# A change to a kernel

A Trainium2 kernel in raw Bass. Each change is traced through the code before it is run; then its result is given, and at the end why.

## The inputs

From the reference program:

~~~python
kernel_name = 'mk_seq_preln_d2_jaxref_r8_7814f9'
~~~

The reference program's inputs, by name, type and shape:

~~~text
L0_attn_x: float32 [8, 512, 128]
L0_attn_w: float32 [384, 128]
L0_attn_w_out: float32 [128, 128]
L0_ffn_router_w: float32 [8, 128]
L0_ffn_w1: float32 [8, 128, 512]
L0_ffn_b1: float32 [8, 512]
L0_ffn_w2: float32 [8, 512, 128]
L0_ffn_b2: float32 [8, 128]
L1_attn_w_attn: float32 [128, 144]
L1_attn_w_proj: float32 [128, 128]
L1_ffn_w_freq_real: float32 [128, 128]
L1_ffn_w_freq_imag: float32 [128, 128]
L1_ffn_bias: float32 [128]
~~~

## The kernel

This version passes the check below. Parts that the changes do not touch are left out, as marked.

~~~python
from contextlib import ExitStack
import concourse.bass as bass
from concourse import mybir
F32 = mybir.dt.float32
BF16 = mybir.dt.bfloat16
U32 = mybir.dt.uint32
I32 = mybir.dt.int32
ALU = mybir.AluOpType
ACT = mybir.ActivationFunctionType
AX = mybir.AxisListType
P = 128
HEADS = 16
# ... lines 13 to 16 left out
class Signal:
    START = 1
    def __init__(self, sem, per, step=1):
        self.sem, self.per, self.step = sem, per, step
    def at(self, turn, nth):
        return turn * (self.per * self.step) + (nth * self.step + self.START)
    def total(self, raised):
        return raised + self.START
def build(nc, x_in, w_qkv, w_out, router_w, w1, b1, w2, b2, w_attn, w_proj, wf_re, wf_im, f_bias,
          consts, out, layout):
    B, T, D = x_in.shape
    E, _, H = w1.shape
    NT = T // P
    L = D // HEADS
    CAP = max(1, int(T * 2.0 / E) + 1)
    HC = H // P
    SCALE = float(L) ** -0.5
    BE = B * E
# ... lines 35 to 37 left out
    NQ = HEADS // 4
    QB = 3
    with ExitStack() as ctx:
# ... lines 41 to 51 left out
        x_sb = sb("x_sb", [P, B, NT, D])
# ... lines 53 to 68 left out
        preset = sb("preset", [P, 16])
# ... lines 70 to 79 left out
        fb_sb = sb("fb_sb", [P, D])
# ... lines 81 to 86 left out
        st6 = sb("st6", [P, 2, NT, 6])
        mv = sb("mv", [P, B, NT, 2])
        sd = sb("sd", [P, B, NT])
        rstd = sb("rstd", [P, B, NT])
        shift1 = sb("shift1", [P, B, NT])
        xln = sb("xln", [P, NT, D])
# ... lines 93 to 112 left out
        s_shift = signal("ln1_shift")
# ... lines 114 to 122 left out
        def x_loads(sp, i):
            for b in range(i * B // 2, (i + 1) * B // 2):
                sp.dma_start(x_sb[:, b], x_in[b].rearrange("(k p) d -> p k d", p=P)).then_inc(s_x[i].sem, 16)
        def prep_sync(sp):
            x_loads(sp, 0)
            sp.dma_start(cst[:, :], consts).then_inc(s_c.sem, 16)
            x_loads(sp, 1)
# ... lines 130 to 133 left out
            ):
                sp.dma_start(dst, src).then_inc(s_we.sem, 16)
            sp.dma_start(b2rep[:, :, :], b2.rearrange("(a e) d -> a e d", a=1).broadcast_to([P, E, D])).then_inc(s_we.sem, 16)
        def prep_act(q):
            for dst, src in (
# ... lines 139 to 147 left out
                (fb_sb[:, :], f_bias.rearrange("(a d) -> a d", a=1).broadcast_to([P, D])),
# ... lines 149 to 173 left out
        def prep_dve(dve):
# ... lines 175 to 185 left out
            nc.vector.tensor_scalar(m_sb[:, :], bank[5][:, 0:D], 1.0 / D, None, ALU.mult).then_inc(s_prep_v.sem, 1)
# ... lines 187 to 192 left out
        def act_preset(act, func):
            n = next(preset_column)
            nc.scalar.activation(preset[:, n:n + 1], ident[:, 0:1], func)
        ln_ve, ln_sd, ln_rstd = signal("ln_var_eps"), signal("ln_std"), signal("ln_rstd")
        class LayerNorm:
            def __init__(self, tag, nth):
                self.nth = nth
                self.six = signal(f"{tag}_bn_stats")
                self.mv = signal(f"{tag}_mean_var")
# ... lines 202 to 208 stand in the diff
                    for k in range(NT):
                        ins = nc.vector.bn_stats(st6[:, r, k, :], x_sb[:, first + r, k, :])
                ins.then_inc(self.six.sem, 1)
# ... lines 212 to 218 stand in the diff
                self.dve_inverse(dve)
            def dve_var_eps(self, dve, turns):
                dve.wait_ge(self.mv.sem, self.mv.total(turns))
                nc.vector.tensor_scalar(sd[:, :, :], mv[:, :, :, 1], EPS, None, ALU.add).then_inc(self.ve.sem, 1)
            def dve_inverse(self, dve):
                dve.wait_ge(self.sd.sem, self.sd.total(self.nth))
                nc.vector.reciprocal(rstd[:, :, :], sd[:, :, :]).then_inc(self.rstd.sem, 1)
                dve.wait_ge(self.rstd.sem, self.rstd.total(self.nth))
            def act_std(self, act):
                act_preset(act, ACT.Sqrt)
                act.wait_ge(self.ve.sem, self.ve.total(self.nth))
                nc.scalar.activation(sd[:, :, :], sd[:, :, :], ACT.Sqrt).then_inc(self.sd.sem, 1)
        ln1, ln2, ln3, ln4 = (LayerNorm(f"ln{n}", n) for n in range(1, 5))
        A = lambda name, per=1: signal("lin_" + name, per)
        a_xln, a_xTp, a_xT = A("xln", NT), A("xT_psum"), A("xT")
# ... lines 234 to 267 left out
        def dve_lin_qsum(dve, b):
            dve.wait_ge(a_qe.sem, a_qe.at(b, 1))
            dve.wait_ge(a_den.sem, a_den.at(b, 0))
            nc.vector.tensor_reduce(qsum[:, :], by_head(qe[:, :, :]), AX.X, ALU.add).then_inc(a_qsum.sem, 1)
        def dve_lin_den(dve, b):
# ... lines 273 to 275 left out
            nc.vector.tensor_tensor(by_head(den[:, :, :]), psN[:, :].rearrange("p (kh l) -> p kh l", l=L),
                                    qsum[:, :].unsqueeze(2).broadcast_to([P, NT * HEADS, L]),
                                    ALU.mult).then_inc(a_den.sem, 1)
            dve.wait_ge(a_den.sem, a_den.at(b, 1))
            nc.vector.reciprocal(den[:, :, :], den[:, :, :]).then_inc(a_rden.sem, 1)
        def dve_lin_prod(dve, b, k):
# ... lines 282 to 284 left out
            nc.vector.tensor_tensor(
                prod[:, k % 2, :].rearrange("p (h m l) -> p h m l", l=L, m=L),
                wide[:, :].rearrange("p (h m l) -> p h m l", l=L, m=L),
                qs[:, k, :].rearrange("p (h l) -> p h l", l=L).unsqueeze(2).broadcast_to([P, HEADS, L, L]), ALU.mult).then_inc(a_prod.sem, 1)
        def dve_lin_reduce(dve, b, k):
# ... lines 290 to 292 left out
            nc.vector.tensor_reduce(
                y_in[:, k, :], prod[:, k % 2, :].rearrange("p (hm l) -> p hm l", l=L), AX.X, ALU.add).then_inc(a_red.sem, 1)
        def dve_lin_state(dve, b):
            dve.wait_ge(a_stp.sem, a_stp.at(b, 1))
            dve.wait_ge(a_yTp.sem, a_yTp.at(b, 0))
            nc.vector.tensor_tensor(state[:, :, :], psS[:, 0:(NT - 1) * D].rearrange("p (k d) -> p k d", d=D),
                                    blockdiag.unsqueeze(1).broadcast_to([P, NT - 1, D]), ALU.mult).then_inc(a_st.sem, 1)
        def dve_lin_residual(dve, b):
            dve.wait_ge(a_o.sem, a_o.at(b, 1))
            nc.vector.tensor_tensor(x_sb[:, b, :, :], x_sb[:, b, :, :],
                                    psN[:, :].rearrange("p (k d) -> p k d", d=D), ALU.add).then_inc(a_x.sem, 1)
        def dve_lin_logits(dve, b):
            dve.wait_ge(a_lgp.sem, a_lgp.at(b, 1))
            dve.wait_ge(a_lr.sem, a_lr.at(b, 1))
            nc.vector.tensor_tensor(lg[:, b], lg[:, b], psR.rearrange("p (k e) -> p k e", e=E), ALU.add).then_inc(a_lg.sem, 1)
        def dve_lin_stats(dve, b):
            dve.wait_ge(a_x.sem, a_x.at(b, 1))
            ln2.dve_sequences(dve, b)
# ... lines 311 to 346 left out
        def act_lin_xln(act, b):
            act.wait_ge(a_xTp.sem, a_xTp.at(b, 0))
            for k in range(NT):
                nc.scalar.activation(xln[:, k, :], x_sb[:, b, k, :], ACT.Identity, bias=shift1[:, b, k:k + 1],
                                     scale=rstd[:, b, k:k + 1]).then_inc(a_xln.sem, 1)
# ... lines 352 to 355 left out
        def act_lin_kx_qv(act, b, par, k, first=False):
            act.wait_ge(a_qkv.sem, a_qkv.at(b, k + 1))
            if k == 0 and not first:
# ... lines 359 to 363 left out
            nc.scalar.activation(kx[:, par, k, :], psq[:, 0:D], ACT.Exp, scale=SCALE).then_inc(a_kx.sem, 1)
            nc.scalar.activation(qv[:, par, k, :], psq[:, D:3 * D + E], ACT.Copy).then_inc(a_qv.sem, 1)
        def act_lin_qe(act, b):
            act.wait_ge(a_qc.sem, a_qc.at(b, 1))
            act.wait_ge(a_qs.sem, a_qs.at(b, 0))
            nc.scalar.activation(qe[:, :, :], q_sh[:, :, :], ACT.Exp, scale=SCALE).then_inc(a_qe.sem, 1)
# ... lines 370 to 389 left out
        def lin_act(act):
            act.wait_ge(s_shift.sem, s_shift.total(1))
            act_lin_xln(act, 0)
            act_lin_xT(act, 0)
            for k in range(NT):
                act_lin_kx_qv(act, 0, 0, k, first=True)
# ... lines 396 to 399 left out
            with nc.scalar.Fori(1, B // 2 - 1) as i:
# ... lines 401 to 405 left out
        def pool_lin_keys(pool, b, par):
            pool.wait_ge(a_kx.sem, a_kx.at(b, NT))
            waits_end(pool)
            nc.gpsimd.tensor_scalar(kx[:, par], kx[:, par], 1e-6, None, ALU.add).then_inc(a_kxe.sem, 1)
        def pool_lin_shift(pool, b, par):
# ... lines 411 to 413 left out
            nc.gpsimd.tensor_tensor(q_sh[:, :, :].rearrange("p k (h l) -> p k h l", l=L), queries(par),
                                    qmax[:, :].rearrange("p (k h) -> p k h", h=HEADS).unsqueeze(3)
                                    .broadcast_to([P, NT, HEADS, L]), ALU.subtract).then_inc(a_qc.sem, 1)
        def pool_lin_logits(pool, b, par):
            pool.wait_ge(a_qv.sem, a_qv.at(b, NT))
            waits_end(pool)
            nc.gpsimd.tensor_tensor(lg[:, b], qv[:, par, :, 2 * D:2 * D + E],
                                    sd[:, b, :].unsqueeze(2).broadcast_to([P, NT, E]), ALU.mult).then_inc(a_lr.sem, 1)
        def pool_lin_qs(pool, b):
# ... lines 423 to 425 left out
            nc.gpsimd.tensor_tensor(qs[:, :, :], qe[:, :, :], den[:, :, :], ALU.mult).then_inc(a_qs.sem, 1)
        def pool_lin_outer(pool, b, par, k, first=False):
# ... lines 428 to 431 left out
            elif not first:
                pool.wait_ge(a_cum.sem, a_cum.at(b - 1, NT + k - 1))
            shape = [P, HEADS, L, L]
            nc.gpsimd.tensor_tensor(
                kv[:, k % 2, :].rearrange("p (h m l) -> p h m l", l=L, m=L),
                kx[:, par, k, :].rearrange("p (h l) -> p h l", l=L).unsqueeze(2).broadcast_to(shape),
                values(par, k).rearrange("p (h m) -> p h m", m=L).unsqueeze(3).broadcast_to(shape),
                ALU.mult).then_inc(a_kv.sem, 1)
# ... lines 440 to 450 left out
        def lin_pool(pool):
# ... lines 452 to 454 left out
            pool_lin_outer(pool, 0, 0, 0, first=True)
            pool_lin_outer(pool, 0, 0, 1, first=True)
            with nc.gpsimd.Fori(0, B // 2 - 1) as i:
# ... lines 458 to 461 left out
        def pe_lin_xT(pe, b, first=False):
            pe.wait_ge(a_xln.sem, a_xln.at(b, NT))
            if not first:
                pe.wait_ge(a_qsT.sem, a_qsT.at(b - 1, 0))
            for k in range(NT):
                ins = nc.tensor.transpose(psT[:, k * P:(k + 1) * P], xln[:, k, :], ident)
# ... lines 468 to 476 left out
        def pe_lin_key_sums(pe, b, par, first=False):
            pe.wait_ge(a_kxe.sem, a_kxe.at(b, 1))
            if not first:
# ... lines 480 to 550 left out
        def lin_pe(pe):
            pe_lin_xT(pe, 0, first=True)
            for k in range(NT):
                pe_lin_qkv(pe, 0, k)
            pe_lin_key_sums(pe, 0, 0, first=True)
# ... lines 556 to 558 left out
            with nc.tensor.Fori(1, B // 2 - 1) as i:
# ... lines 560 to 566 left out
        r_xln = R("xln", NT)
# ... lines 568 to 587 left out
        first = scratch("first", [P, BE])
# ... lines 589 to 606 left out
        def route_dve(dve):
            nc.vector.scalar_tensor_tensor(out=shift1[:, :, :], in0=mv[:, :, :, 0], scalar=-1.0, in1=rstd[:, :, :],
                                           op0=ALU.mult, op1=ALU.mult).then_inc(s_shift.sem, 1)
            rows = lg[:, :, :, :].rearrange("p b k e -> p (b k) e")
            spread = lambda t: t.unsqueeze(2).broadcast_to([P, B * NT, E])
            dve.wait_ge(a_lg.sem, a_lg.total(B))
            nc.vector.tensor_tensor(rows, rows, spread(rstd[:, :, :].rearrange("p b k -> p (b k)")),
                                    ALU.mult).then_inc(r_soft.sem, 1)
# ... lines 615 to 617 left out
            nc.vector.tensor_tensor(rows, rows, spread(rmax[:, :]), ALU.subtract).then_inc(r_soft.sem, 1)
            dve.wait_ge(r_exp.sem, r_exp.total(1))
            nc.vector.tensor_reduce(rmax[:, :], rows, AX.X, ALU.add).then_inc(r_soft.sem, 1)
# ... lines 621 to 623 left out
            for j in range(NT // 2):
                nc.vector.tensor_tensor(sc[:, j].rearrange("p a b e -> p b a e"), lg[:, :, j::NT // 2, :],
                                        rmax[:, :].rearrange("p (b k) -> p b k", k=NT)[:, :, j::NT // 2].unsqueeze(3)
                                        .broadcast_to([P, B, 2, E]), ALU.mult).then_inc(r_soft.sem, 1)
# ... lines 628 to 641 left out
            for rows, take in ((slice(0, BE), slice(0, P)), (slice(BE, P), slice(P, 0, -1))):
                nc.vector.tensor_copy(lists[rows, 0, :], slot_v[rows, take])
                ins = nc.vector.tensor_scalar(lists[rows, 1, :], slot_t[rows, take], half_base[rows, :], None, ALU.add)
            ins.then_inc(r_row.sem, 1)
            nc.vector.tensor_copy(ends[:, :, 0], slot_v[:, 0:P + 1:P])
            nc.vector.tensor_scalar(ends[:, :, 1], slot_t[:, 0:P + 1:P], half_base[:, :], None, ALU.add).then_inc(r_row.sem, 1)
# ... lines 648 to 653 left out
            nc.vector.tensor_tensor(first[:, :], val_a, flat, ALU.is_ge).then_inc(r_merge.sem, 1)
            nc.vector.tensor_tensor(apart[:, :], row_a, row_f[:, :], ALU.subtract).then_inc(r_merge.sem, 1)
            dve.wait_ge(r_merge.sem, r_merge.total(4))
            nc.vector.tensor_tensor(apart[:, :], apart[:, :], first[:, :], ALU.mult).then_inc(r_merge.sem, 1)
            dve.wait_ge(r_merge.sem, r_merge.total(5))
            nc.vector.tensor_tensor(row_f[:, :], apart[:, :], row_f[:, :], ALU.add).then_inc(r_merge.sem, 1)
# ... lines 660 to 662 left out
            nc.vector.tensor_tensor(slot_tok[:, :], row_f[:, :], row_base, ALU.subtract).then_inc(r_slotT.sem, 1)
# ... lines 664 to 669 left out
            nc.vector.tensor_tensor(l_apart[:, :], at[:, 1:2], l_row[:, :], ALU.subtract).then_inc(r_lmerge.sem, 1)
            dve.wait_ge(r_lmerge.sem, r_lmerge.total(4))
            nc.vector.tensor_tensor(last_v[:, :], last_v[:, :], at[:, 0:1], ALU.max).then_inc(r_lmerge.sem, 1)
            nc.vector.tensor_tensor(l_apart[:, :], l_apart[:, :], l_first[:, :], ALU.mult).then_inc(r_lmerge.sem, 1)
            dve.wait_ge(r_lmerge.sem, r_lmerge.total(6))
            nc.vector.tensor_tensor(l_row[:, :], l_apart[:, :], l_row[:, :], ALU.add).then_inc(r_lmerge.sem, 1)
            dve.wait_ge(r_lmerge.sem, r_lmerge.total(7))
            nc.vector.tensor_copy(last_u[:, :], l_row[:, :]).then_inc(r_lastu.sem, 1)
            nc.vector.tensor_tensor(last_t[:, :], l_row[:, :], half_base[0:BE, :], ALU.subtract).then_inc(r_lmerge.sem, 1)
# ... lines 679 to 682 left out
            nc.vector.tensor_scalar(rest_l[:, :], tokens_f[0:BE, :], last_t[:, 0:1], last_v[:, 0:1],
                                    ALU.is_equal, ALU.mult).then_inc(r_last.sem, 1)
# ... lines 685 to 687 left out
        def act_route_xln(act, b, k):
            nc.scalar.activation(rx[:, b, k, :], x_sb[:, b, k, :], ACT.Identity, bias=shift1[:, b, k:k + 1],
                                 scale=rstd[:, b, k:k + 1]).then_inc(r_xln.sem, 1)
        def route_act(act):
            act_preset(act, ACT.Exp)
            act.wait_ge(s_shift.sem, s_shift.total(2))
# ... lines 694 to 696 left out
            nc.scalar.activation(lg[:, :, :, :], lg[:, :, :, :], ACT.Exp).then_inc(r_exp.sem, 1)
# ... lines 698 to 700 left out
            act_preset(act, ACT.Gelu)
# ... lines 702 to 715 left out
        def route_sync(sp):
            for b in range(B):
                sp.wait_ge(r_xln.sem, r_xln.total((b + 1) * NT))
                sp.dma_start(of_sequence(xln_dram, b), rx[:, b]).then_inc(r_xd, 16)
# ... lines 720 to 725 stand in the diff
        m_g = [[count(f"gathered_{par}{half}") for half in range(2)] for par in range(2)]
        m_xgp, m_xg, m_hp, m_h = count("xT_psum"), count("xT"), count("hidden_psum"), count("hidden")
        m_yp, m_y, m_pl = count("y_psum"), count("y_gated"), count("places")
        m_full, m_taken, m_restp = count("side_bank_filled"), count("side_bank_emptied"), count("rest_psum")
        m_sc = {b: count(f"scattered_{b}") for b in BY_DMA}
        m_back = {b: count(f"x_back_{b}") for b in BY_DMA}
        m_done = count("x_updated")
# ... lines 733 to 742 left out
        place = scratch("place", [P, len(BY_PE), T])
        psX, psH, psYe = (bank[0], bank[1]), (wide[:, 0:512], wide[:, 512:1024], bank[5]), (bank[2], bank[7])
        side = bank[6]
        rest_bank = (bank[0], bank[1], bank[5], wide[:, 0:512], wide[:, 512:1024])
        PHASES = 2 * E
        LAST_XT, LAST_HIDDEN, LAST_OUTPUT, LAST_T, REST = 0, 1, 2, 3, 4
        fill_no = {}
        def note_fill(key):
            fill_no[key] = len(fill_no) + 1
        for e in range(E):
            for b in BY_PE if e else ():
                note_fill(("scatter", e - 1, b))
            if e in (LAST_XT, LAST_HIDDEN, LAST_OUTPUT, LAST_T):
                note_fill(("last", e))
            for b in BY_PE if e == REST else ():
                note_fill(("rest", b))
        for b in BY_PE:
            note_fill(("scatter", E - 1, b))
        def moe_sync(sp):
            for b in BY_DMA:
                sp.wait_ge(a_x.sem, a_x.total(B))
                sp.dma_start(of_sequence(x_dram, b), x_sb[:, b]).then_inc(m_xw, 16)
            for b in BY_DMA:
                sp.wait_ge(m_sc[b], 16 * E)
                sp.dma_start(x_sb[:, b], of_sequence(x_dram, b)).then_inc(m_back[b], 16)
# ... lines 768 to 771 left out
        def pool_moe_scatter(pool, e, b):
            if e:
                pool.wait_ge(m_sc[b], 16 * e)
            nc.gpsimd.indirect_dma_start(
                out=x_dram, out_offset=bass.IndirectOffsetOnAxis(ap=row_u[:, b * E + e:b * E + e + 1], axis=0),
                in_=yg[:, e % 2, b, :], in_offset=None, compute_op=ALU.add).then_inc(m_sc[b], 16)
# ... lines 778 to 783 left out
        def moe_pool(pool):
# ... lines 785 to 792 left out
            pool.wait_ge(m_xw, 16 * len(BY_DMA))
            for p in range(PHASES):
# ... lines 795 to 798 left out
                for b in range(half * G, half * G + G):
                    if b in BY_DMA:
# ... lines 801 to 804 left out
        def dve_moe_gated(dve, e, half):
# ... lines 806 to 809 left out
            if e >= 2:
                for b in seqs:
                    if b in BY_DMA:
                        dve.wait_ge(m_sc[b], 16 * (e - 1))
                    else:
                        dve.wait_ge(m_full, fill_no["scatter", e - 2, b])
            seqs = slice(seqs[0], seqs[-1] + 1)
            nc.vector.tensor_tensor(yg[:, e % 2, seqs, :], psYe[half][:, :].rearrange("p (b d) -> p b d", d=D),
                                    b2rep[:, e, :].unsqueeze(1).broadcast_to([P, G, D]), ALU.add).then_inc(m_yb, 1)
            dve.wait_ge(m_yb, 2 * e + half + 1)
            nc.vector.tensor_tensor(yg[:, e % 2, seqs, :], yg[:, e % 2, seqs, :],
                                    gate[:, seqs, e].unsqueeze(2).broadcast_to([P, G, D]), ALU.mult).then_inc(m_y, 1)
        def dve_moe_place(dve, e, j):
            b = BY_PE[j]
            if e == 0:
                dve.wait_ge(r_slotT.sem, r_slotT.total(3))
            else:
                dve.wait_ge(m_full, fill_no["scatter", e - 1, b])
            nc.vector.tensor_scalar(place[:, j, :], tokens_f[:, :], slot_tok[:, b * E + e:b * E + e + 1],
                                    None, ALU.is_equal).then_inc(m_pl, 1)
        def dve_moe_add(dve, key, b):
            dve.wait_ge(m_full, fill_no[key])
            nc.vector.tensor_tensor(x_sb[:, b], x_sb[:, b], side[:, :].rearrange("p (k d) -> p k d", d=D),
                                    ALU.add).then_inc(m_taken, 1)
        def dve_moe_last(dve, stage_no):
            by_seq = seqmask[0:BE, :].unsqueeze(2).broadcast_to([BE, B, D])
            dve.wait_ge(m_full, fill_no["last", stage_no])
            if stage_no == LAST_XT:
                nc.vector.tensor_copy(xlT[:, :], side[:, 0:BE]).then_inc(m_taken, 1)
            elif stage_no == LAST_HIDDEN:
                nc.vector.tensor_tensor(
                    hl_in[:, :, :, :].rearrange("p e c b -> p (e c) b"),
                    side[:, 0:E * HC * B].rearrange("p (n b) -> p n b", b=B),
                    b1T[:, :].unsqueeze(2).broadcast_to([P, E * HC, B]), ALU.add).then_inc(m_taken, 1)
            elif stage_no == LAST_OUTPUT:
                nc.vector.tensor_tensor(ylT[:, :, :].rearrange("p b e -> p e b"),
                                        side[:, 0:BE].rearrange("p (e b) -> p e b", b=B),
                                        b2T[:, :].unsqueeze(2).broadcast_to([P, E, B]), ALU.add).then_inc(m_taken, 1)
# ... lines 848 to 853 stand in the diff
            for p in range(PHASES):
                e, half = divmod(p, 2)
                if p + 2 < PHASES:
                    dve_moe_xT(dve, e + 1, half)
                if half == 0 and e:
                    for b in BY_PE:
                        dve_moe_add(dve, ("scatter", e - 1, b), b)
                if half == 1:
                    for j in range(len(BY_PE)):
                        dve_moe_place(dve, e, j)
                    if ("last", e) in fill_no:
                        dve_moe_last(dve, e)
# ... lines 866 to 885 stand in the diff
                for c in range(HC):
                    act.wait_ge(m_hp, HC * q + c + 1)
                    if q >= 2:
                        act.wait_ge(m_yp, q - 1)
                    nc.scalar.activation(hT[:, half, c, :], psH[(HC * q + c) % 3], ACT.Gelu,
                                         bias=b1T[:, e * HC + c:e * HC + c + 1]).then_inc(m_h, 1)
                    if q == 2 * LAST_HIDDEN + 3 and c == 0:
                        act.wait_ge(m_taken, fill_no["last", LAST_HIDDEN])
# ... lines 894 to 919 left out
        def pe_moe_scatter(pe, e, b):
            pe.wait_ge(m_y, 2 * e + b // G + 1)
            pe.wait_ge(m_pl, len(BY_PE) * e + BY_PE.index(b) + 1)
            pe.wait_ge(m_taken, fill_no["scatter", e, b] - 1)
            for k in range(NT):
                ins = nc.tensor.matmul(side[:, k * D:(k + 1) * D], place[:, BY_PE.index(b), k * P:(k + 1) * P],
                                       yg[:, e % 2, b, :], start=True, stop=True)
            ins.then_inc(m_full, 1)
        def pe_moe_last(pe, stage_no, i):
            if fill_no["last", stage_no] > 1:
                pe.wait_ge(m_taken, fill_no["last", stage_no] - 1)
# ... lines 931 to 956 left out
        def pe_moe_rest_of_dma(pe, j):
# ... lines 958 to 961 left out
            pe_moe_rest(pe, BY_DMA[j], rest_bank[j]).then_inc(m_restp, 1)
        def pe_moe_side(pe, e, half, i):
            if half == 0 and e and i:
                pe_moe_scatter(pe, e - 1, BY_PE[i - 1])
            if half == 1 and ("last", e) in fill_no:
                pe_moe_last(pe, e, i)
            if half == 1 and e == REST and i:
                if i == 1:
                    pe.wait_ge(r_last.sem, r_last.total(1))
                b = BY_PE[i - 1]
                pe.wait_ge(m_taken, fill_no["rest", b] - 1)
# ... lines 973 to 976 left out
        def moe_pe(pe):
# ... lines 978 to 992 left out
            for b in BY_PE:
                pe_moe_scatter(pe, E - 1, b)
        Q = lambda name, per=1, step=1: signal("mqa_" + name, per, step)
        q_init = Q("buffers_set")
        q_xln, q_xTp, q_xT, q_qp = Q("xln", NT), Q("xT_psum"), Q("xT"), Q("q_psum")
# ... lines 998 to 1002 left out
        f_c, f_xln, f_xTp, f_xT, f_yp, f_b, f_x, f_out = (
            F("centered"), F("xln"), F("xT_psum"), F("xT"), F("y_psum"), F("biased"), F("x_updated"), F("stored", 1, 16))
# ... lines 1005 to 1009 left out
        NM = len(max_units)
        PER_QUAD = NM // NQ
# ... lines 1012 to 1037 left out
        fx = scratch("fx", [P, 2, NT, D])
# ... lines 1039 to 1042 left out
        psA, psM2, psE, psO = bank[0], (bank[1], bank[2]), (wide, wide2), bank[7]
# ... lines 1044 to 1055 left out
        for s in (*range(SHIFT_STEP, STEPS), *range(SHIFT_STEP)):
# ... lines 1057 to 1059 left out
            for spot in PLACES:
                n = 0 if spot not in spots else IN_STEP[s] // len(spots) + (spots.index(spot) < IN_STEP[s] % len(spots))
# ... lines 1062 to 1072 left out
        AFTER_TAIL = max_in[RESIDUAL_STEP, "A"].start
        LAST_BEFORE_XT = max(u for u in range(AFTER_TAIL) if unit_bank[u] == 0)
        IN_LAST_TURN = B - 1
        SQRT_STEP = RESIDUAL_STEP + 1
# ... lines 1077 to 1107 stand in the diff
            if j >= 2:
                act.wait_ge(f_yp.sem, f_yp.at(j - 2, 1))
            nc.scalar.activation(fxT[:, j % 2, :], psFT[:, :], ACT.Copy).then_inc(f_xT.sem, 1)
        def pe_filter_xT(pe, j):
# ... lines 1112 to 1114 left out
            for k in range(NT):
                ins = nc.tensor.transpose(psFT[:, k * P:(k + 1) * P], fx[:, j % 2, k, :], ident)
            ins.then_inc(f_xTp.sem, 1)
        def pe_filter_product(pe, j):
            pe.wait_ge(f_xT.sem, f_xT.at(j, 1))
            if j == IN_LAST_TURN:
                pe.wait_ge(q_x.sem, q_x.at(j, 1))
            elif j >= 2:
                pe.wait_ge(f_x.sem, f_x.at(j - 2, 1))
            else:
                pe.wait_ge(q_x.sem, q_x.at(B - 2, 1))
            for k in range(NT):
                ins = nc.tensor.matmul(psFY[j % 2][:, k * D:(k + 1) * D], fxT[:, j % 2, k * P:(k + 1) * P], m_sb[:, :],
                                       start=True, stop=True)
            ins.then_inc(f_yp.sem, 1)
        def fill_k_slots(ops, n):
            return ops(kx3[:, :, :, n, :], kp[:, n].unsqueeze(2).broadcast_to([P, NT, PARTS, L]))
        def split(dve, sig, b, whole, rest, parts, ops=range(2 * PARTS - 1)):
            for n in ops:
# ... lines 1134 to 1138 left out
                else:
                    nc.vector.tensor_tensor(rest, whole if n == 1 else rest, part, ALU.subtract).then_inc(sig.sem, 1)
        def dve_k_parts(dve, b, ops=range(5)):
            dve.wait_ge(q_kv.sem, q_kv.at(b, 1))
            dve.wait_ge(q_kx.sem, q_kx.at(b, 0))
            split(dve, q_kpart, b, kv2[:, :, 0:L], k_rest[:, :, :], [kp[:, n] for n in range(PARTS)], ops)
        def dve_k_slots(dve, b):
            dve.wait_ge(q_kpart.sem, q_kpart.at(b, 5))
            dve.wait_ge(q_kTp.sem, q_kTp.at(b, 0))
            for n in range(PARTS):
                fill_k_slots(nc.vector.tensor_copy, n).then_inc(q_kx.sem, 1)
        def dve_q_parts(dve, b, ops=range(1, 5)):
            split(dve, q_qpart, b, psA[:, :], q_rest[:, :], [qp[:, n] for n in range(PARTS)], ops)
# ... lines 1152 to 1161 left out
        def dve_max(dve, b, units, bank_of):
            for n in units:
                k, h, nh = max_units[n]
                w = P * (k + 1)
                if n == 0:
                    dve.wait_ge(q_mpart.sem, q_mpart.at(b, 0))
                dve.wait_ge(q_smp.sem, q_smp.at(b, n + 1))
                if n >= 4:
                    dve.wait_ge(q_mx.sem, q_mx.at(b, n - 3))
                elif b:
                    dve.wait_ge(q_mx.sem, q_mx.at(b - 1, NM - 3 + n))
                for hh in range(nh):
                    at = slice(hh * w, hh * w + w)
                    ins = nc.vector.tensor_tensor_reduce(
                        out=masked[:, n % 4, at], in0=bank_of(n)[:, at], in1=mask_qk[:, T - w:T], scale=1.0, scalar=LEAST,
                        op0=ALU.add, op1=ALU.max, accum_out=mx[:, k, h + hh:h + hh + 1])
                ins.then_inc(q_mx.sem, 1)
        bank_in_turn = lambda n: bank[unit_bank[n]]
        bank_at_start = lambda n: psM4[n % len(psM4)]
        def dve_shift(dve, b):
            dve.wait_ge(q_mx.sem, q_mx.at(b, NM))
            nc.vector.tensor_scalar(mx[:, :, :], mx[:, :, :], -1.0, None, ALU.mult).then_inc(q_neg.sem, 1)
# ... lines 1184 to 1190 left out
        def dve_divide(dve, b, k):
            dve.wait_ge(q_oTp.sem, q_oTp.at(b, k + 1))
            ps = psM2[k % 2][:, :].rearrange("p (h c) -> p h c", c=32)
            nc.vector.reciprocal(rd[:, k % 2, :], ps[:, :, L]).then_inc(q_rd.sem, 1)
            dve.wait_ge(q_rd.sem, q_rd.at(b, k + 1))
            dve.wait_ge(q_yTp.sem, q_yTp.at(b, 0))
            nc.vector.tensor_tensor(y2[:, k, :].rearrange("p (h l) -> p h l", l=L), ps[:, :, 0:L],
                                    rd[:, k % 2, :].unsqueeze(2).broadcast_to([P, HEADS, L]),
# ... lines 1199 to 1209 stand in the diff
                    if tail and s == RESIDUAL_STEP and place == "C":
                        dve_residual(dve, b - 1)
                    if middle and s == SHIFT_STEP and place == "A":
                        dve_shift(dve, b + 1)
                    if middle and s == SHIFT_STEP + 1 and place == "A":
                        dve_shift_T(dve, b + 1)
                    if middle and s < SHIFT_STEP:
                        dve_max(dve, b + 1, max_in[s, place], bank_in_turn)
                    elif front and s >= SHIFT_STEP:
                        dve_max(dve, b + 2, max_in[s, place], bank_in_turn)
# ... lines 1220 to 1225 left out
                        dve_stats(dve, b - 1)
                    if front and s in Q_SPLIT_STEPS and place in "AC":
                        dve_q_parts(dve, b + 2, (2 * Q_SPLIT_STEPS.index(s) + "AC".index(place) + 1,))
                    if front and s == K_SPLIT_STEP:
# ... lines 1230 to 1253 stand in the diff
            dve_max(dve, 0, range(2 * PER_QUAD, NM), bank_at_start)
            dve_shift(dve, 0)
            dve_shift_T(dve, 0)
# ... lines 1257 to 1264 stand in the diff
                dve_filter_residual(dve, j - 2)
                dve_filter_xln(dve, j)
            for j in range(IN_LAST_TURN - 2, IN_LAST_TURN):
                dve_filter_residual(dve, j)
            for k in range(NT):
                dve_divide(dve, B - 1, k)
# ... lines 1271 to 1278 stand in the diff
            pool.wait_ge(q_p.sem, q_p.at(b, n + 1))
            waits_end(pool)
            nc.gpsimd.affine_select(out=pexp[:, n % 4, :, 0:P], in_=pexp[:, n % 4, :, 0:P],
                                    pattern=[[0, 2], [1, P]], compare_op=ALU.is_ge, fill=0.0, base=0,
                                    channel_multiplier=-1).then_inc(q_pc.sem, 1)
        def mqa_pool(pool):
            with nc.gpsimd.Fori(0, B) as b:
                for n in range(NX):
                    pool_causal(pool, b, n)
# ... lines 1288 to 1294 stand in the diff
            act.wait_ge(q_kvp.sem, q_kvp.at(b, 0))
            nc.scalar.activation(xT[:, :], psA[:, :], ACT.Copy).then_inc(q_xT.sem, 1)
        def act_q_first_part(act, b):
# ... lines 1298 to 1312 left out
        def act_exp(act, b, step, halves=(0, 1)):
            w = T - P * (step % NT)
            for n in (2 * step + half for half in halves):
                act.wait_ge(q_sp.sem, q_sp.at(b, n + 1))
                act.wait_ge(q_av.sem, q_av.at(b, step - 1 if b or step else 0))
                nc.scalar.activation(pexp[:, n % 4, :, 0:w],
                                     psE[n % 2][:, :].rearrange("p (h t) -> p h t", h=2)[:, :, 0:w],
                                     ACT.Exp, scale=SCALE).then_inc(q_p.sem, 1)
# ... lines 1321 to 1324 left out
        def act_yT(act, b):
            act.wait_ge(q_yTp.sem, q_yTp.at(b, 1))
            act.wait_ge(q_prp.sem, q_prp.at(b, 0))
            nc.scalar.activation(y2T[:, :], psM2[0][:, :], ACT.Copy).then_inc(q_yT.sem, 1)
        def act_turn(act, b, tail=True, front=True):
            for s in range(STEPS):
# ... lines 1331 to 1334 left out
                        act_exp(act, b, s + 1, (half,))
                    elif b + 1 < B:
                        act_exp(act, b + 1, 0, (half,))
# ... lines 1338 to 1344 stand in the diff
                if front and s in XLN_STEPS:
                    i = XLN_STEPS.index(s)
                    act_xln(act, b + 2, (2 * i, 2 * i + 1))
# ... lines 1348 to 1350 left out
                    act_q_first_part(act, b + 2)
                if front and s == KV_STEP:
                    act_kv(act, b + 2)
# ... lines 1354 to 1362 stand in the diff
            act.wait_ge(s_zero.sem, s_zero.total(2))
            for b in range(2):
                if b:
                    act_kv(act, 1)
                act.wait_ge(q_kTp.sem, q_kTp.at(b, 1))
                nc.scalar.activation(kTm[0:QR, b, :], psA[:, :].bitcast(BF16)[0:QR, 0:T], ACT.Copy).then_inc(q_kTm.sem, 1)
# ... lines 1369 to 1380 stand in the diff
                sp.wait_ge(q_sp.sem, q_sp.at(b - QB, NX))
            for n in range(PARTS):
                sp.wait_ge(q_qpart.sem, q_qpart.at(b, 2 * n + 1))
                for j in range(PARTS):
                    row = (n * PARTS + j) * L
                    sp.dma_start(qT[row:row + L, b % QB, :, :], qp[:, n, :]).then_inc(q_row.sem, 16)
        def sp_shift_rows(sp, b):
            sp.wait_ge(q_mT.sem, q_mT.at(b, 1))
            sp.dma_start(qT[QR:QR + PARTS, b % QB, :, :], mT[:, :]).then_inc(q_mrow.sem, 16)
        def mqa_sync(sp):
            sp.wait_ge(s_zero.sem, s_zero.total(2))
            for b in range(2):
                sp_q_rows(sp, b)
            sp_shift_rows(sp, 0)
            for b in range(B - 1):
                if b + 2 < B:
                    sp_q_rows(sp, b + 2)
                sp_shift_rows(sp, b + 1)
        def pe_xT(pe, b, first=False):
            pe.wait_ge(q_xln.sem, q_xln.at(b, NT))
            if not first:
# ... lines 1402 to 1404 left out
            for k in range(NT):
                ins = nc.tensor.transpose(psA[:, k * P:(k + 1) * P], xln[:, k, :], ident)
# ... lines 1407 to 1490 left out
        def pe_back(pe, b, k):
# ... lines 1492 to 1494 left out
            elif b == B - 1:
                pe.wait_ge(f_x.sem, f_x.at(IN_LAST_TURN - 1 - k, 1))
# ... lines 1497 to 1499 left out
            for qd in range(NQ):
                ins = nc.tensor.transpose(psM2[k % 2][:, qd * P:(qd + 1) * P], oT[:, qd, k * P:(k + 1) * P], ident)
            ins.then_inc(q_oTp.sem, 1)
        def pe_yT(pe, b):
            pe.wait_ge(q_y.sem, q_y.at(b, NT))
            for k in range(NT):
                ins = nc.tensor.transpose(psM2[0][:, k * P:(k + 1) * P], y2[:, k, :], ident)
            ins.then_inc(q_yTp.sem, 1)
        def pe_project(pe, b):
            pe.wait_ge(q_yT.sem, q_yT.at(b, 1))
            for k in range(NT):
                ins = nc.tensor.matmul(psM2[1][:, k * D:(k + 1) * D], y2T[:, k * P:(k + 1) * P], wp_sb[:, :],
                                       start=True, stop=True)
            ins.then_inc(q_prp.sem, 1)
        def pe_turn(pe, b, tail=True, middle=True, front=True):
            for s in range(STEPS):
                for place in PLACES:
                    if place in "AB":
                        half = "AB".index(place)
# ... lines 1519 to 1542 left out
                    if front and (s, place) == (Q_STEP, "B"):
                        pe_q(pe, b + 2)
                    if front and (s, place) == (KV_STEP, "B"):
                        pe_kv(pe, b + 2)
# ... lines 1547 to 1552 stand in the diff
            pe_kT(pe, 0)
# ... lines 1554 to 1559 stand in the diff
            pe_kT(pe, 1)
            pe_max_at_start(pe, range(3 * PER_QUAD, NM))
            pe_shift(pe, 0, True)
            pe_max(pe, 1, range(AHEAD), True)
# ... lines 1564 to 1566 left out
            pe_filter_product(pe, IN_LAST_TURN - 1)
            for k in range(NT):
                pe_back(pe, B - 1, k)
            pe_yT(pe, B - 1)
            pe_project(pe, B - 1)
# ... lines 1572 to 1580 stand in the diff
        def _(sp):
            prep_sync(sp)
            sp.wait_ge(s_started, ALL)
            route_sync(sp)
            moe_sync(sp)
            mqa_sync(sp)
            filter_sync(sp)
        @block.scalar
        def _(act):
# ... lines 1590 to 1592 left out
            ln1.act_std(act)
            act_preset(act, ACT.Exp)
            lin_act(act)
            act.wait_ge(s_started, ALL)
# ... lines 1597 to 1604 stand in the diff
            prep_pe(pe)
            lin_pe(pe)
            pe.wait_ge(s_started, ALL)
# ... lines 1608 to 1611 left out
        def _(dve):
# ... lines 1613 to 1615 left out
            for i in range(B // 2):
                if i % 2 == 0:
                    dve.wait_ge(s_x[i // 2].sem, s_x[i // 2].total(16 * B // 2))
                ln1.dve_sequences(dve, i, 2)
            ln1.dve_var_eps(dve, B // 2)
            prep_dve(dve)
            ln1.dve_inverse(dve)
            nc.vector.scalar_tensor_tensor(out=shift1[:, :, :], in0=mv[:, :, :, 0], scalar=-1.0, in1=rstd[:, :, :],
                                           op0=ALU.mult, op1=ALU.mult).then_inc(s_shift.sem, 1)
            lin_dve(dve)
            dve.wait_ge(s_started, ALL)
# ... lines 1627 to 1633 stand in the diff
            start_signals(pool)
            lin_pool(pool)
            route_pool(pool)
            moe_pool(pool)
            mqa_pool(pool)
def constants():
# ... lines 1640 to 1643 left out
    parts = {
# ... lines 1645 to 1653 left out
        "row_base": np.broadcast_to(512.0 * (np.arange(64) // 8)[None, :], (P, 64)),
# ... lines 1655 to 1658 left out
    layout, at = {}, 0
# ... lines 1660 to 1683 left out
~~~

## The check

Each version is built for the chip and then run in the instruction-level simulator with its race detector on. The run must end, and the outputs must be finite and agree with the reference within bounds. A version can fail by a data race, a semaphore race, a deadlock, NaN or inf, wrong values, a read of memory that it has not written, or a refusal by the build. The simulator fills memory that was never written with NaN and refuses most reads of bytes that still belong to an earlier tile.

## Change 1, to the kernel above

~~~diff
--- before.py
+++ after.py
@@ -202,7 +202,7 @@
                 self.ve, self.sd, self.rstd = ln_ve, ln_sd, ln_rstd
             def dve_sequences(self, dve, i, n=1):
                 self.dve_sequences_of(dve, i, n * i, n)
-            def dve_sequences_of(self, dve, i, first, n=1):
+            def dve_sequences_of(self, dve, i, first, n=1, to=None):
                 dve.wait_ge(self.mv.sem, self.mv.at(i, 0))
                 waits_end(dve)
                 for r in range(n):
@@ -212,7 +212,7 @@
                 dve.wait_ge(self.six.sem, self.six.at(i, 1))
                 for r in range(n):
                     for k in range(NT):
-                        ins = nc.vector.bn_aggr(mv[:, first + r, k, :], st6[:, r, k, :])
+                        ins = nc.vector.bn_aggr(mv[:, first + r if to is None else to, k, :], st6[:, r, k, :])
                 ins.then_inc(self.mv.sem, 1)
             def dve_rstd(self, dve):
                 self.dve_var_eps(dve, B)
@@ -720,6 +720,7 @@
         G = B // 2
         BY_PE = (5, 6, 7)
         BY_DMA = tuple(b for b in range(B) if b not in BY_PE)
+        SEQ = BY_PE + BY_DMA
         count = lambda name: ctx.enter_context(nc.semaphore("moe_" + name))
         m_lg, m_lx, m_lh, m_yb = count("last_gathered"), count("last_xT"), count("last_hidden"), count("biased")
         m_xw = count("x_in_dram")
@@ -848,6 +849,18 @@
             else:
                 nc.vector.tensor_tensor(rest_r[0:BE, :, :], side[0:BE, 0:D].unsqueeze(1).broadcast_to([BE, B, D]),
                                         by_seq, ALU.mult).then_inc(m_taken, 1)
+        def dve_moe_add_rest(dve, b):
+            j = BY_DMA.index(b)
+            dve.wait_ge(m_back[b], 16)
+            dve.wait_ge(m_restp, j + 1)
+            nc.vector.tensor_tensor(x_sb[:, b], x_sb[:, b], rest_bank[j].rearrange("p (k d) -> p k d", d=D),
+                                    ALU.add).then_inc(m_done, 1)
+        def dve_moe_stats(dve, n):
+            if SEQ[n] in BY_PE:
+                dve.wait_ge(m_taken, fill_no["scatter", E - 1, SEQ[n]])
+            else:
+                dve.wait_ge(m_done, BY_DMA.index(SEQ[n]) + 1)
+            ln3.dve_sequences_of(dve, n, SEQ[n], to=n)
         def moe_dve(dve):
             dve_moe_xT(dve, 0, 0)
             dve_moe_xT(dve, 0, 1)
@@ -866,20 +879,6 @@
                     for b in BY_PE if e == REST else ():
                         dve_moe_add(dve, ("rest", b), b)
                 dve_moe_gated(dve, e, half)
-            for b in BY_PE:
-                dve_moe_add(dve, ("scatter", E - 1, b), b)
-            order = BY_PE + BY_DMA
-            for n, b in enumerate(order):
-                if b in BY_PE:
-                    dve.wait_ge(m_taken, fill_no["scatter", E - 1, b])
-                else:
-                    j = BY_DMA.index(b)
-                    dve.wait_ge(m_back[b], 16)
-                    dve.wait_ge(m_restp, j + 1)
-                    nc.vector.tensor_tensor(x_sb[:, b], x_sb[:, b], rest_bank[j].rearrange("p (k d) -> p k d", d=D),
-                                            ALU.add).then_inc(m_done, 1)
-                    dve.wait_ge(m_done, j + 1)
-                ln3.dve_sequences_of(dve, n, b)
         def moe_act(act):
             for q in range(PHASES):
                 e, half = divmod(q, 2)
@@ -1077,31 +1076,33 @@
         FILTER_AT = {s: j for j, s in enumerate((6, 7, 9, 10, 12, 13, 15))}
         assert len(FILTER_AT) == IN_LAST_TURN
         psFT, psFY = bank[0], (bank[1], bank[2])
-        def dve_var_eps(dve, lo, hi):
-            dve.wait_ge(ln4.mv.sem, ln4.mv.total(hi))
-            dve.wait_ge(q_xln.sem, q_xln.at(B, 0))
+        def dve_var_eps(dve, norm, lo, hi):
+            dve.wait_ge(norm.mv.sem, norm.mv.total(hi))
+            if norm is ln4:
+                dve.wait_ge(q_xln.sem, q_xln.at(B, 0))
             nc.vector.tensor_scalar(sd[:, lo:hi, :], mv[:, lo:hi, :, 1], EPS, None, ALU.add).then_inc(ln_ve.sem, 1)
         def dve_inverse(dve, lo, hi, nth):
             dve.wait_ge(ln_sd.sem, ln_sd.total(nth))
             nc.vector.reciprocal(rstd[:, lo:hi, :], sd[:, lo:hi, :]).then_inc(ln_rstd.sem, 1)
             dve.wait_ge(ln_rstd.sem, ln_rstd.total(nth))
-        def act_std(act, lo, hi, nth):
-            act_preset(act, ACT.Sqrt)
+        def act_std(act, lo, hi, nth, preset=True):
+            if preset:
+                act_preset(act, ACT.Sqrt)
             act.wait_ge(ln_ve.sem, ln_ve.total(nth))
             nc.scalar.activation(sd[:, lo:hi, :], sd[:, lo:hi, :], ACT.Sqrt).then_inc(ln_sd.sem, 1)
         def dve_filter_xln(dve, j):
             if j >= 2:
                 dve.wait_ge(f_xTp.sem, f_xTp.at(j - 2, 1))
             token = lambda a: a.unsqueeze(2).broadcast_to([P, NT, D])
-            nc.vector.tensor_tensor(fx[:, j % 2], x_sb[:, j], token(mv[:, j, :, 0]), ALU.subtract).then_inc(f_c.sem, 1)
+            nc.vector.tensor_tensor(fx[:, j % 2], x_sb[:, SEQ[j]], token(mv[:, j, :, 0]), ALU.subtract).then_inc(f_c.sem, 1)
             dve.wait_ge(f_c.sem, f_c.at(j, 1))
             nc.vector.tensor_tensor(fx[:, j % 2], fx[:, j % 2], token(rstd[:, j, :]), ALU.mult).then_inc(f_xln.sem, 1)
-            nc.vector.tensor_tensor(x_sb[:, j], x_sb[:, j], fb_sb[:, :].unsqueeze(1).broadcast_to([P, NT, D]),
+            nc.vector.tensor_tensor(x_sb[:, SEQ[j]], x_sb[:, SEQ[j]], fb_sb[:, :].unsqueeze(1).broadcast_to([P, NT, D]),
                                     ALU.add).then_inc(f_b.sem, 1)
         def dve_filter_residual(dve, j):
             dve.wait_ge(f_yp.sem, f_yp.at(j, 1))
             dve.wait_ge(f_b.sem, f_b.at(j, 1))
-            nc.vector.tensor_tensor(x_sb[:, j], x_sb[:, j], psFY[j % 2][:, :].rearrange("p (k d) -> p k d", d=D),
+            nc.vector.tensor_tensor(x_sb[:, SEQ[j]], x_sb[:, SEQ[j]], psFY[j % 2][:, :].rearrange("p (k d) -> p k d", d=D),
                                     ALU.add).then_inc(f_x.sem, 1)
         def act_filter_xT(act, j):
             act.wait_ge(f_xTp.sem, f_xTp.at(j, 1))
@@ -1199,11 +1200,11 @@
                                     ALU.mult).then_inc(q_y.sem, 1)
         def dve_residual(dve, b):
             dve.wait_ge(q_prp.sem, q_prp.at(b, 1))
-            nc.vector.tensor_tensor(x_sb[:, b], x_sb[:, b], psM2[1][:, :].rearrange("p (k d) -> p k d", d=D),
+            nc.vector.tensor_tensor(x_sb[:, SEQ[b]], x_sb[:, SEQ[b]], psM2[1][:, :].rearrange("p (k d) -> p k d", d=D),
                                     ALU.add).then_inc(q_x.sem, 1)
         def dve_stats(dve, b):
             dve.wait_ge(q_x.sem, q_x.at(b, 1))
-            ln4.dve_sequences(dve, b)
+            ln4.dve_sequences_of(dve, b, SEQ[b], to=b)
         def dve_turn(dve, b, tail=True, middle=True, front=True):
             for s in range(STEPS):
                 for place in PLACES:
@@ -1230,24 +1231,45 @@
                         dve_k_parts(dve, b + 2, {"A": (0,), "B": (1,), "C": (2, 3), "D": (4,)}[place])
                 if front and s == SLOT_STEP:
                     dve_k_slots(dve, b + 2)
+        def dve_ln3_shift(dve, lo, hi):
+            nc.vector.scalar_tensor_tensor(out=shift1[:, lo:hi, :], in0=mv[:, lo:hi, :, 0], scalar=-1.0, in1=rstd[:, lo:hi, :],
+                                           op0=ALU.mult, op1=ALU.mult).then_inc(s_shift.sem, 1)
         def mqa_dve(dve):
-            nc.vector.scalar_tensor_tensor(out=shift1[:, :, :], in0=mv[:, :, :, 0], scalar=-1.0, in1=rstd[:, :, :],
-                                           op0=ALU.mult, op1=ALU.mult).then_inc(s_shift.sem, 1)
+            last_scatter = lambda b: ("scatter", E - 1, b)
+            for n in range(2):
+                dve_moe_add(dve, last_scatter(SEQ[n]), SEQ[n])
+                dve_moe_stats(dve, n)
+            dve_var_eps(dve, ln3, 0, 2)
+            dve_moe_add_rest(dve, SEQ[3])
+            dve_inverse(dve, 0, 2, 3)
+            dve_ln3_shift(dve, 0, 2)
             nc.vector.tensor_copy(wq2[:, :].rearrange("p (l h) -> p l h", l=L),
                                   wa_sb[:, 0:D].rearrange("p (h l) -> p l h", l=L)).then_inc(q_init.sem, 1)
+            dve_moe_add(dve, last_scatter(SEQ[2]), SEQ[2])
+            dve_moe_stats(dve, 2)
+            dve_moe_stats(dve, 3)
+            dve_moe_add_rest(dve, SEQ[4])
+            dve_moe_stats(dve, 4)
+            dve_q_parts(dve, 0)
             nc.vector.memset(mask_qk[:, 0:T - P], 0.0)
             nc.vector.tensor_copy(mask_qk[:, T - P:T], causal_qk).then_inc(q_init.sem, 1)
             nc.vector.memset(vx[:, :, :, :], 0.0)
             nc.vector.tensor_copy(kTe[64:P, :, :], shift_rows[64:P, :].unsqueeze(2).broadcast_to([64, 2, T])).then_inc(q_init.sem, 1)
+            dve_k_parts(dve, 0)
+            dve_k_slots(dve, 0)
             dve.wait_ge(q_init.sem, q_init.total(3))
             nc.vector.memset(vx[:, :, :, L:L + 1], 1.0).then_inc(q_init.sem, 1)
             dve.wait_ge(q_init.sem, q_init.total(4))
-            dve_q_parts(dve, 0)
-            dve_k_parts(dve, 0)
-            dve_k_slots(dve, 0)
             dve_v(dve, 0, 0)
+            for n in range(5, B):
+                dve_moe_add_rest(dve, SEQ[n])
+                dve_moe_stats(dve, n)
+            dve_var_eps(dve, ln3, 2, B)
             dve_kTe(dve, 0, 0)
-            dve_max(dve, 0, range(2 * PER_QUAD), bank_at_start)
+            dve_max(dve, 0, range(PER_QUAD), bank_at_start)
+            dve_inverse(dve, 2, B, 4)
+            dve_ln3_shift(dve, 2, B)
+            dve_max(dve, 0, range(PER_QUAD, 2 * PER_QUAD), bank_at_start)
             dve_q_parts(dve, 1)
             dve_k_parts(dve, 1)
             dve_k_slots(dve, 1)
@@ -1257,8 +1279,8 @@
             dve_max(dve, 1, range(AHEAD), bank_in_turn)
             for b in range(B):
                 dve_turn(dve, b, tail=b > 0, middle=b + 1 < B, front=b + 2 < B)
-            dve_var_eps(dve, 0, IN_LAST_TURN)
-            dve_inverse(dve, 0, IN_LAST_TURN, 4)
+            dve_var_eps(dve, ln4, 0, IN_LAST_TURN)
+            dve_inverse(dve, 0, IN_LAST_TURN, 5)
             for j in range(2):
                 dve_filter_xln(dve, j)
             for j in range(2, IN_LAST_TURN):
@@ -1271,8 +1293,8 @@
             dve_residual(dve, B - 1)
             dve_stats(dve, B - 1)
             dve.wait_ge(q_x.sem, q_x.total(B))
-            dve_var_eps(dve, B - 1, B)
-            dve_inverse(dve, B - 1, B, 5)
+            dve_var_eps(dve, ln4, B - 1, B)
+            dve_inverse(dve, B - 1, B, 6)
             dve_filter_xln(dve, B - 1)
             dve_filter_residual(dve, B - 1)
         def pool_causal(pool, b, n):
@@ -1288,7 +1310,7 @@
         def act_xln(act, b, tiles=range(NT)):
             act.wait_ge(q_xTp.sem, q_xTp.at(b, 0))
             for k in tiles:
-                nc.scalar.activation(xln[:, k, :], x_sb[:, b, k, :], ACT.Identity, bias=shift1[:, b, k:k + 1],
+                nc.scalar.activation(xln[:, k, :], x_sb[:, SEQ[b], k, :], ACT.Identity, bias=shift1[:, b, k:k + 1],
                                      scale=rstd[:, b, k:k + 1]).then_inc(q_xln.sem, 1)
         def act_xT(act, b):
             act.wait_ge(q_xTp.sem, q_xTp.at(b, 1))
@@ -1338,7 +1360,7 @@
                 if tail and s == YT_STEP:
                     act_yT(act, b - 1)
                 if b == B - 1 and s == SQRT_STEP:
-                    act_std(act, 0, IN_LAST_TURN, 4)
+                    act_std(act, 0, IN_LAST_TURN, 5)
                     act_preset(act, ACT.Exp)
                 if b == B - 1 and s in FILTER_AT:
                     act_filter_xT(act, FILTER_AT[s])
@@ -1354,9 +1376,12 @@
                 if front and s == KT_STEP:
                     act_kT(act, b + 2, b % 2)
         def mqa_act(act):
+            act_std(act, 0, 2, 3)
             act.wait_ge(s_shift.sem, s_shift.total(3))
             act_xln(act, 0)
             act_xT(act, 0)
+            for b in BY_DMA:
+                act.wait_ge(m_back[b], 16)
             act_q_first_part(act, 0)
             act_xln(act, 1)
             act_kv(act, 0)
@@ -1369,12 +1394,15 @@
                 if b == 0:
                     act_xT(act, 1)
                     act_q_first_part(act, 1)
+                    act_std(act, 2, B, 4, preset=False)
+                    act_preset(act, ACT.Exp)
+            act.wait_ge(s_shift.sem, s_shift.total(4))
             act_exp(act, 0, 0)
             for b in range(B):
                 act_turn(act, b, tail=b > 0, front=b + 2 < B)
             act_quad(act, B - 1, NQ - 1)
             act_yT(act, B - 1)
-            act_std(act, B - 1, B, 5)
+            act_std(act, B - 1, B, 6)
             act_filter_xT(act, B - 1)
         def sp_q_rows(sp, b):
             if b >= QB:
@@ -1547,6 +1575,7 @@
                     if front and (s, place) == (KT_STEP, "B"):
                         pe_kT(pe, b + 2)
         def mqa_pe(pe):
+            pe.wait_ge(m_done, 1)
             pe_xT(pe, 0, first=True)
             pe_q(pe, 0)
             pe_kv(pe, 0)
@@ -1554,6 +1583,7 @@
             pe.wait_ge(q_init.sem, q_init.total(4))
             pe_xT(pe, 1, first=True)
             pe_q(pe, 1)
+            pe.wait_ge(m_done, len(BY_DMA))
             pe_max_at_start(pe, range(2 * PER_QUAD))
             pe_kv(pe, 1)
             pe_max_at_start(pe, range(2 * PER_QUAD, 3 * PER_QUAD))
@@ -1572,9 +1602,9 @@
             pe_filter_xT(pe, B - 1)
             pe_filter_product(pe, B - 1)
         def filter_sync(sp):
-            with nc.sync.Fori(0, B) as i:
-                sp.wait_ge(f_x.sem, f_x.at(i, 1))
-                sp.dma_start(out[i].rearrange("(k p) d -> p k d", p=P), x_sb[:, i]).then_inc(f_out.sem, 16)
+            for j in range(B):
+                sp.wait_ge(f_x.sem, f_x.at(j, 1))
+                sp.dma_start(out[SEQ[j]].rearrange("(k p) d -> p k d", p=P), x_sb[:, SEQ[j]]).then_inc(f_out.sem, 16)
             sp.wait_ge(f_out.sem, f_out.total(16 * B))
         block = ctx.enter_context(nc.Block())
         @block.sync
@@ -1597,8 +1627,6 @@
             ln2.act_std(act)
             route_act(act)
             moe_act(act)
-            ln3.act_std(act)
-            act_preset(act, ACT.Exp)
             mqa_act(act)
         @block.tensor
         def _(pe):
@@ -1627,7 +1655,6 @@
             ln2.dve_rstd(dve)
             route_dve(dve)
             moe_dve(dve)
-            ln3.dve_rstd(dve)
             mqa_dve(dve)
         @block.gpsimd
         def _(pool):
~~~

### Trace

1. Hunks in order.
- `dve_sequences_of` gains `to=None`; `bn_aggr` writes `mv[:, to]` when it is given.
- `SEQ = BY_PE + BY_DMA` = (5,6,7,0,1,2,3,4).
- New `dve_moe_add_rest` (`m_back`, `m_restp`, `rest_bank`, `m_done`) and `dve_moe_stats` (`ln3`, `mv[:, n]`).
- `moe_dve` loses its closing adds and statistics.
- `dve_var_eps` takes a norm; `act_std` takes `preset`; the filter functions, residual, `dve_stats` and `act_xln` index `x_sb[:, SEQ[..]]`.
- `mqa_dve` interleaves the MoE tail with the attention start; the LN3 inverse and shift are split into 0:2 and 2:B.
- ln4's turn numbers become 5 and 6.
- `mqa_act` gets two `act_std` calls, five `m_back` waits and an `s_shift` wait.
- `mqa_pe` gets two `m_done` waits.
- `filter_sync` is unrolled with `SEQ[j]`; the old ln3 calls are removed.

2. Signal counts. `total(n)` is n+1 with START 1, so it means n increments. ln1 and ln2 raise `ln_ve`, `ln_sd`, `ln_rstd` once each. Now ln3 raises 3 (0:2) and 4 (2:B), ln4 raises 5 and 6. The ACT calls are `act_std(act, 0, 2, 3)`, `(2, B, 4)`, `(0, IN_LAST_TURN, 5)`, `(B - 1, B, 6)`. DVE's `dve_inverse` uses 3, 4, 5, 6 in the same order. `s_shift`: 1 and 2 earlier, 3 after the first half, 4 after the second; ACT waits `total(3)` and `total(4)`. All agree. Preset columns: one Sqrt and one Exp are removed, one Sqrt and one Exp are added, so the count of columns in `preset` [P,16] is unchanged.

3. Is the second half started with too few statistics? `ln3.mv` rises once per `dve_moe_stats`: n=0,1, then 2, 3, 4, then 5 to 7. `dve_var_eps(dve, ln3, 0, 2)` waits for 2 and the second for B=8, both met before it in DVE order. Each `bn_stats` waits `self.mv.at(i, 0)`, so `st6` is free, and `bn_aggr` waits `six.at(i, 1)`. The conditional index parses as `(first + r) if to is None else to`, so ln1 and ln2 keep their slots.

4. Index consistency. `mv`, `rstd` and `shift1` are now in turn order n, `x_sb` and `out` in SEQ order. `act_xln` pairs `x_sb[:, SEQ[b]]` with `shift1[:, b]`; `dve_filter_xln` pairs `x_sb[:, SEQ[j]]` with `mv[:, j]`, `rstd[:, j]`; residual and ln4 statistics use `SEQ[b]`; the store writes `out[SEQ[j]]` from `x_sb[:, SEQ[j]]`. First trip 0: sequence 5; trip 3: sequence 0; trip 7: sequence 4. Sequences do not mix in attention or filter, so the permutation cancels. `f_out` still gets 8 increments of 16 and the final wait is `total(16 * B)`.

5. The order of the MoE tail: can DVE block? Adds of 5 and 6 come first, which lets PE pass `m_taken >= fill_no - 1` for 6 and then for 7. Next is `dve_moe_add_rest(dve, SEQ[3])`, j=0, waiting `m_back[0]` and `m_restp` 1. `m_back` depends on SP and the pool scatters, fed by `m_y`, already finished by DVE. The scatters close `moe_pe`, so the rest products must be issued before them (their calls are in lines left out). Scatter 7 waits only for 6 to be taken. No cycle.

6. PSUM banks. Does `pe_xT(0)` overwrite `rest_bank[0]`, which is bank[0] = psA? `pe.wait_ge(m_done, 1)` follows its reader j=0. `rest_bank[1]`, bank[5] and both halves of `wide` are read by the later adds; `pe_max_at_start` stands behind `pe.wait_ge(m_done, len(BY_DMA))`. The side bank[6] is read for sequence 7 before DVE raises `m_done` 2, and `dve_moe_stats(dve, 2)` waits its `m_taken`, so that wait covers bank[6] as well. Between the two waits PE runs xT, q, kv, kT of 0 and xT, q of 1. xT, q and kT are seen in psA by their readers. The output bank of `pe_kv` is left out; nothing printed puts it in an unread rest bank.

7. Scratch memory reused while scatters still read it. DVE now sets `mask_qk`, `vx`, `kTe` before the last `m_back` waits of its own. Are they ordered behind the scatters? ACT waits all five `m_back` before `act_q_first_part(act, 0)`, and `dve_q_parts(dve, 0)`, whose `ops=range(1, 5)` continue from that first part, stands before those memsets. The wait inside `split` is left out, but the remaining parts subtract what ACT produces, so it must exist. The PE side closes too: ACT's first part reads `pe_q(0)`, issued after all of `moe_pe`, and the Trainium skill says matmuls complete in program order. `wq2`, `xln` and `xT` are written earlier. `xln` is a plain `sb` buffer from the attention phase; the allocations of `wq2` and `xT` are left out.

8. Start of attention across engines, by hand. ACT: std 3, shift 3, xln(0), xT(0), `m_back` waits, first part 0, xln(1), kv(0). xln(1) needs only `shift1[:, 1]` and `rstd[:, 1]`, in the first half. DVE: `wq2` (q_init 1), tail of 7, 0, 1, q_parts(0), mask (2), kTe fill (3), k_parts(0), k_slots(0), ones (4), v(0). PE's `q_init.total(4)` stands after `pe_kT(0)`, which needs k_slots(0); DVE gets past that without PE's later work. Could `pe_q(0)` need more than q_init 1? Its wait is left out; its weights are `wq2`, which is written before q_parts(0) blocks.

9. Second half. DVE adds 2, 3, 4 (j=2, 3, 4), raises `ln_ve` 4, then `dve_kTe(0)` and `dve_max` for the first quad. kTe needs kTm(0), which ACT copies before its b==0 block. The max needs PE past `m_done` 5 (raised) and past `pe_q(1)`, which needs ACT's xT(1); that is ahead of `act_std(2, B, 4)` and independent of DVE's inverse. Then ACT raises `ln_sd` 4 and DVE inverts. Is there a cycle through `pe_kv(1)`? It waits on q_parts(1), which DVE reaches after the rest of the first two quads; ACT needs kv(1) only at b=1. ACT's wait for `s_shift` 4 comes after that loop and before `act_turn(0)`, the first reader of `shift1[:, 2]`. This is free of a cycle.

10. Overlap on statistics buffers. While DVE writes `rstd[:, 2:8]` and `shift1[:, 2:8]`, ACT may read only rows 0 and 1; the bytes are disjoint. `sd[:, 2:8]` passes DVE to ACT to DVE through `ln_ve` 4 and `ln_sd` 4. ln4's writes to `mv[:, b]` come after the LN3 shift on the same engine, with `s_shift` and many waits between. ln4 keeps its guard `q_xln.at(B, 0)` against late `rstd` readers.

11. Same-engine visibility. The Trainium skill warns that a Vector read-after-write needs a semaphore. `dve_moe_stats` waits `m_taken` or `m_done` for the add just made; `dve_inverse` waits `ln_rstd` before the shift reads `rstd`; `ln3.mv` is waited before `sd`. `dve_moe_add_rest(4)` is followed by its own stats wait, and for sequence 0 `m_done` 1 is waited in `dve_moe_stats(dve, 3)`.

12. Weighing. Counts, permutation and order of waits close on the printed lines. The riskiest new access is PE's early write of bank[0] and the setup memsets beside an unfinished MoE tail; `pe.wait_ge(m_done, 1)` and ACT's `m_back` waits before `act_q_first_part(act, 0)` close them. What remains is the unseen placement of `wq2`, `xT` and the kv bank. The forecast is a pass.

Verdict before the run: it passes the check (chance of passing: 79 in 100).

### Result

The version passed the check. It also gave the right result on a Trainium2 chip.

## Why change 1 passed

A near version deadlocked:

~~~text
DeadlockException: Deadlock detected!
simulate(): machine quiescent with 7 timeline(s) still parked — deadlock:
  Core 0: ACT waits for PE, PE waits for DVE, DVE waits for ACT.
  The program has branches, so an instruction said to be still to come may never run.
  Core 0: ACT is stuck at I-867 (EventSemaphore, just before kernel.py:1328): mqa_kv_psum (Sem204) is 2 and must be >= 3. PE I-3580 (Matmult, kernel.py:1444) would add 1, but comes 17 instructions after I-3550, where PE is stuck; 6 more instructions would add to it.
[cut]
~~~

From that version to this one:

~~~diff
--- before.py
+++ after.py
@@ -1390,6 +1390,4 @@
                 if b:
                     act_kv(act, 1)
-                    act_std(act, 2, B, 4, preset=False)
-                    act_preset(act, ACT.Exp)
                 act.wait_ge(q_kTp.sem, q_kTp.at(b, 1))
                 nc.scalar.activation(kTm[0:QR, b, :], psA[:, :].bitcast(BF16)[0:QR, 0:T], ACT.Copy).then_inc(q_kTm.sem, 1)
@@ -1397,4 +1395,6 @@
                     act_xT(act, 1)
                     act_q_first_part(act, 1)
+                    act_std(act, 2, B, 4, preset=False)
+                    act_preset(act, ACT.Exp)
             act.wait_ge(s_shift.sem, s_shift.total(4))
             act_exp(act, 0, 0)
~~~

The easiest place to break is the three-engine start of attention. `mqa_dve` calls `dve_inverse(dve, 2, B, 4)` between the first and second quads of `dve_max(dve, 0, ...)`, so DVE halts until ACT has raised `ln_sd` a fourth time. What keeps this safe is that `act_std(act, 2, B, 4, preset=False)` stands in the `if b == 0:` block, after `act_q_first_part(act, 1)` and ahead of `act_kv(act, 1)`.

The near version had the call after `act_kv(act, 1)`. Its message has ACT parked with `mqa_kv_psum` at 2, needing 3. With `START = 1` that is one raise, and the second is needed, for turn 1. PE issues `pe_kv(pe, 1)` only after `pe_max_at_start(pe, range(2 * PER_QUAD))`. The message puts PE at I-3550, 17 instructions before the raise; the printed part does not name that wait, but likely it is for a bank that DVE's second quad must free. DVE likely stands in the inverse, waiting for `ln_sd`. That closes the printed cycle, ACT on PE, PE on DVE, DVE on ACT.

The deciding rule is program order: each engine meets its waits in the order of its queue, and an unmet wait holds the instructions behind it, so a raise must stand ahead of any wait on the same engine that can only be met after that raise. The message confirms the cycle.

The trace in hindsight. The forecast was right. Step 9 decided it: it asked about a cycle through `pe_kv(1)` and closed it because ACT reaches that result only at b=1, after the second square root; the near run shows that same cycle.

Step 5 (where the rest products are issued), step 6 (output bank of `pe_kv`), step 7 (the wait inside `split`, allocations of `wq2` and `xT`), step 8 (the wait of `pe_q`) and step 9 (the waits of `pe_kv`) rested on left-out lines. The pass settles them for the simulator's check; the chip run adds only that the result was right. Step 12 ranked the early bank[0] write above the ordering that failed nearby. It also named only buffer placement as still open, though the left-out waits of steps 7 to 9 could have hidden a deadlock.

To carry over. When a statistics step is split and its square root is moved among another phase's calls, place it before any wait on that engine that needs work queued behind the consumer of the square root; walk all three queues in order.
